# A change to a kernel

A Trainium2 kernel in Tile. Each change is traced through the code before it is run; then its result is given, and at the end why.

## The inputs

From the reference program:

~~~python
kernel_name = 'mk_hybrid_d1_jaxref_r8_64bb93'
~~~

The reference program's inputs, by name, type and shape:

~~~text
L0_attn_a_x: float32 [8, 512, 128]
L0_attn_a_Wq: float32 [128, 128]
L0_attn_a_Wk: float32 [128, 128]
L0_attn_a_Wv: float32 [128, 128]
L0_attn_a_Wb: float32 [16, 128]
L0_attn_a_Wo: float32 [128, 128]
L0_attn_a_conv_q: float32 [128, 4]
L0_attn_a_conv_k: float32 [128, 4]
L0_attn_a_conv_v: float32 [128, 4]
L0_attn_a_o_norm_w: float32 [8]
L0_attn_b_Wq: float32 [128, 128]
L0_attn_b_Wk: float32 [128, 128]
L0_attn_b_Wv: float32 [128, 128]
L0_attn_b_Wo: float32 [128, 128]
L0_attn_b_bo: float32 [128]
L0_ffn_Wg: float32 [128, 8]
L0_ffn_W1: float32 [8, 128, 256]
L0_ffn_W2: float32 [8, 256, 128]
~~~

## The kernel

This version passes the check below. Parts that the changes do not touch are left out, as marked.

~~~python
from contextlib import ExitStack
import concourse.bass as bass
import concourse.tile as tile
from concourse import mybir
from concourse.masks import make_identity
from concourse._compat import with_exitstack
F32 = mybir.dt.float32
BF16 = mybir.dt.bfloat16
I32 = mybir.dt.int32
AF = mybir.ActivationFunctionType
ALU = mybir.AluOpType
AX = mybir.AxisListType
PSUM = bass.MemoryType.PSUM
DRAM = bass.MemoryType.DRAM
P = 128
NH = 16
HD = 8
NB = 8
CH = 64
HB = 4
NE = 8
NF = 256
NBK = 15
V1 = HD + 1
TK = 4
SUB = 4
LANES = 4
LEAD = 4
WTS = 4
GENERAL = 5
SETS = 3
AHEAD = 8
DENSE = ('g6', 'f7', 'g7')
BIG = float(1 << 30)
LN_EPS = 1e-5
ATT_A_EPS = 1e-6
ATT_B_EPS = 1e-5
TABLES = ("exp", "silu", "sqrt")
TABLE_OF = {AF.Exp: "exp", AF.Tanh: "exp", AF.Silu: "silu", AF.Sqrt: "sqrt"}
class Event:
    at = None
class Weaver:
    def __init__(self):
        self.clock = {}
        self.table = None
        self.now, self.on, self.lag = 0.0, None, 0.0
        self.live = []
        self.rank = 0
    def took(self, engine, us, lag=0.1, table=None, lands=0.0):
        start = max(self.clock.get(engine, 0.0), self.now if engine == self.on else self.seen())
        if table and table != self.table:
            self.table = table
            start += 1.3
        self.clock[engine] = start + us
        self.now, self.on, self.lag = start + us + lands, engine, lag
    def seen(self):
        return self.now + self.lag
    def goes_on(self, at):
        if at > self.seen():
            self.now, self.on, self.lag = at, None, 0.0
    def spawn(self, stream, rank=None):
        ended = Event()
        def run():
            yield from stream
            ended.at = self.seen()
        state = self.now, self.on, self.lag
        self.live.append([state, self.rank if rank is None else rank, run(), None])
        return ended
    def run(self):
        def start(one):
            (at, was_on, lag), rank, _, on = one
            if isinstance(on, Event):
                return max(at + lag, on.at), rank
            if on in TABLES:
                loading = 1.3 if on != self.table else 0.0
                return max(at + (lag if was_on != "ACT" else 0.0), self.clock.get("ACT", 0.0)) + loading, rank
            return max(at + (lag if was_on != on else 0.0), self.clock.get(on, 0.0)), rank
        while self.live:
            able = [r for r in self.live if not isinstance(r[3], Event) or r[3].at is not None]
            assert able, "all streams wait"
            one = min(able, key=start)
            self.now, self.on, self.lag = one[0]
            if isinstance(one[3], Event):
                self.goes_on(one[3].at)
            self.rank = one[1]
            try:
                one[3] = next(one[2])
            except StopIteration:
                self.live.remove(one)
            if isinstance(one[3], int):
                one[1], one[3] = one[3], None
            one[0] = self.now, self.on, self.lag
class Slots:
    def __init__(self, weaver, pool, shape, key, n, held=None):
        self.weaver, self.pool, self.shape, self.key, self.held = weaver, pool, shape, key, held
        self.free = [(0.0, i) for i in range(n)]
        self.freed = Event()
        self.taken = {}
    def take(self, name):
        while not self.free:
            yield self.freed
        at, i = min(self.free)
        self.free.remove((at, i))
        self.weaver.goes_on(at)
        if self.held:
            t = self.held[i]
        else:
            t = self.pool.tile(self.shape, F32, tag=f"{self.key}{i}", name=f"{self.key}_{name}")
        self.taken[id(t)] = t, i
        return t
    def give(self, t):
        _, i = self.taken.pop(id(t))
        self.free.append((self.weaver.seen(), i))
        self.freed.at = self.weaver.seen()
        self.freed = Event()
class Timed:
    def __init__(self, weaver, engine, key):
        self.weaver, self.engine, self.key = weaver, engine, key
    def __getattr__(self, op):
        call = getattr(self.engine, op)
        def issue(*args, **kw):
            r = call(*args, **kw)
            self.weaver.took(*duration(self.key, op, args, kw))
            return r
        return issue
def free_size(ap):
    n = 1
    for d in ap.shape[1:]:
        n *= d
    return n
def duration(key, op, args, kw):
    if op == "dma_start":
        return key, 0.4, 0.0, None, 2.6
    if op == "value_load":
        return key, 0.75, 0.0
    if op == "indirect_dma_start":
        return key, 1.3, 0.0, None, 3.0
    if key == "PE":
        if op == "transpose":
            return key, 0.2, 0.15
        return key, max(free_size(args[2]) * 1.95e-3, 0.32), 0.15
    out = args[0] if args else kw["out"]
    n = free_size(out)
    if op == "tensor_reduce":
        n = free_size(args[1])
    if key == "ACT":
        table = TABLE_OF.get(args[2]) if op == "activation" else None
        return key, (0.39 if "bias" in kw else 0.2) + n * 0.76e-3, 0.1, table
    if key == "POOL" and ALU.pow in args:
        return key, 1.05, 0.1
    if key == "POOL":
        return key, 0.15 + n * (1.8e-3 if n > 512 else 2.2e-3), 0.1
    if op == "reciprocal":
        return key, 0.15 + n * 6.5e-3, 0.0
    if op == "bn_stats":
        return key, 0.28, 0.0
    return key, 0.16 + n * 1.04e-3, 0.0
@with_exitstack
def kernel_body(
    ctx: ExitStack,
    tc: tile.TileContext,
    x: bass.AP,
    a_wT: bass.AP,
    a_woT: bass.AP,
    a_conv: bass.AP,
    a_onorm: bass.AP,
    b_wT: bass.AP,
    b_woT: bass.AP,
    b_bo: bass.AP,
    f_wg: bass.AP,
    f_w1: bass.AP,
    f_w2: bass.AP,
    out: bass.AP,
):
    nc = tc.nc
    B, T, D = x.shape
    NCH = T // CH
    ND = NH * HD
    const = ctx.enter_context(tc.tile_pool(name="const", bufs=1))
    dram = ctx.enter_context(tc.tile_pool(name="dram", bufs=2, space=DRAM))
    xp = ctx.enter_context(tc.tile_pool(name="xp", bufs=LEAD + 2))
    work = ctx.enter_context(tc.tile_pool(name="work", bufs=1))
    small = ctx.enter_context(tc.tile_pool(name="small", bufs=1))
    pair = ctx.enter_context(tc.tile_pool(name="pair", bufs=2))
    slots = ctx.enter_context(tc.tile_pool(name="slots", bufs=1))
    ps = ctx.enter_context(tc.tile_pool(name="ps", bufs=1, space=PSUM))
    factors = ps.tile([P, 2, 2, SUB, TK, HD], F32, name="factors")
    weaver = Weaver()
    spawn = weaver.spawn
    pe = Timed(weaver, nc.tensor, "PE")
    dve = Timed(weaver, nc.vector, "DVE")
    act = Timed(weaver, nc.scalar, "ACT")
    pool = Timed(weaver, nc.gpsimd, "POOL")
    sp = Timed(weaver, nc.sync, "SP")
    wa = const.tile([P, 3 * D + NH], F32, name="wa")
    nc.sync.dma_start(wa, a_wT)
    cw = const.tile([P, 3, 4], F32, name="cw")
    nc.scalar.dma_start(cw, a_conv)
    woa = const.tile([P, D], F32, name="woa")
    nc.scalar.dma_start(woa, a_woT)
    onw = const.tile([P, 1], F32, name="onw")
    nc.scalar.dma_start(onw, a_onorm)
    wg = const.tile([P, NE + 1], F32, name="wg")
    nc.scalar.dma_start(wg[:, 0:NE], f_wg)
    nc.vector.memset(wg[:, NE:], 1.0 / D)
    w12 = dram.tile([NE, P, 2 * NF], F32, name="w12", bufs=1)
    wb = const.tile([P, 3 * D], F32, name="wb")
    wob = const.tile([P, D], F32, name="wob")
    bob = const.tile([P, D], F32, name="bob")
    ident = const.tile([P, P], F32, name="ident")
    make_identity(nc, ident)
    centre = const.tile([P, P], F32, name="centre")
    nc.vector.tensor_scalar(centre, ident, 1.0 / D, None, ALU.subtract)
    squares = const.tile([P, D], BF16, name="squares")
    nc.vector.tensor_scalar(woa, woa, onw, None, ALU.mult)
    tri = const.tile([P, P], F32, name="tri")
    nc.gpsimd.memset(tri, 1.0)
    nc.gpsimd.affine_select(
        out=tri, in_=tri, compare_op=ALU.is_ge, fill=0.0, base=0, pattern=[[1, P]], channel_multiplier=-1
    )
    nc.gpsimd.memset(tri[0:CH, CH:P], 0.0)
    hmask = const.tile([P, ND + NH], F32, name="hmask")
    nc.gpsimd.memset(hmask, 1.0)
    for lo, w in ((0, HD), (ND, 1)):
        hm = hmask[:, lo : lo + NH * w].rearrange("p (h e) -> p h e", e=w)
        nc.gpsimd.affine_select(
            out=hm, in_=hm, compare_op=ALU.is_ge, fill=0.0, base=0,
            pattern=[[-HD, NH], [0, w]], channel_multiplier=1,
        )
        nc.gpsimd.affine_select(
            out=hm, in_=hm, compare_op=ALU.is_ge, fill=0.0, base=HD - 1,
            pattern=[[HD, NH], [0, w]], channel_multiplier=-1,
        )
    rank = const.tile([P, HB, NE], F32, name="rank")
    for e in range(NE):
        nc.vector.memset(rank[:, :, e : e + 1], float(NE - e))
    earlier = const.tile([P, P], BF16, name="earlier")
    ones = const.tile([P, P], BF16, name="ones")
    below = const.tile([P, NE + 1, NE], F32, name="below")
    first = const.tile([1, NBK, NE - 1], F32, name="first")
    helds = [const.tile([P, HB + 1, NE], BF16, name=f"held_{i}") for i in range(SETS)]
    rows_by_expert = [
        [dram.tile([NBK * P, D], F32, name=f"{way}_{i}", bufs=1) for way in ("there", "back")]
        for i in range(SETS)
    ]
    def blocks(rows):
        return rows.rearrange("(i p) d -> p i d", p=P)
    mhalf = const.tile([P, HB], F32, name="mhalf")
    nc.gpsimd.memset(mhalf, -0.5)
    wc = const.tile([P, 3, 4, D], F32, name="wc")
    late = const.tile([P, NB, 3], F32, name="late")
    nc.gpsimd.memset(late, 0.0)
    sbd = const.tile([P, NB, ND + NH], F32, name="sbd")
    v1s = [const.tile([P, ND + NH], F32, name=f"v1_{i}") for i in range(3)]
    for i in range(3):
        nc.gpsimd.memset(v1s[i][:, ND:], 1.0)
    def held_in(n, shape, key, pool_=slots):
        return Slots(weaver, pool_, shape, key, n)
    banks = held_in(GENERAL, [P, 512], "s", ps)
    long_banks = held_in(7 - GENERAL, [P, 512], "y", ps)
    ys = held_in(4, [P, NB, CH], "y")
    sts = held_in(2, [P, TK + 1, (SUB + 1) * HD * HD + 16], "st")
    def by_step(t):
        t = t[:, :, 0 : (SUB + 1) * HD * HD]
        return t.rearrange("p i (s m d) -> p s i m d", s=SUB + 1, m=HD)
# ... lines 266 to 271 left out
    qss = held_in(1, [P, (NH + 2) * HD * HD], "qs")
    qTs = held_in(2, [P, P], "qT")
    nds = held_in(2, [P, ND + NH], "nd")
    dns = held_in(2, [P, NH], "dn")
    ups = held_in(1, [P, 2, ND + NH], "up")
    xsTs = held_in(3, [P, HB * P], "xsT")
    hTs = held_in(3, [P, HB * P], "hT")
    ybs = held_in(2, [P, HB, D], "yb")
    xns = held_in(LANES + 1, [P, HB, D], "xn")
    ms = [held_in(3, [P, HB, D], f"m{i}") for i in range(SETS)]
    wts = held_in(SETS * WTS, [P, 2 * NF], "wt")
    ahead = [Slots(weaver, None, None, "ahead", AHEAD, list(range(AHEAD))) for _ in range(SETS)]
    sets = Slots(weaver, None, None, "set", SETS, list(range(SETS)))
    def loading_later_weights():
        for w, by in ((wb, b_wT), (wob, b_woT), (bob, b_bo.to_broadcast([P, D]))):
            yield "SP"
            sp.dma_start(w, by)
        fire("wb")
        zero = yield from ms[0].take("zero")
        yield "POOL"
        pool.memset(zero, 0.0)
        yield "POOL"
        pool.memset(earlier, 1.0)
        nc.gpsimd.affine_select(
            out=earlier, in_=earlier, compare_op=ALU.is_gt, fill=0.0, base=0, pattern=[[1, P]],
            channel_multiplier=-1,
        )
        nc.gpsimd.memset(ones, 1.0)
        nc.gpsimd.memset(below, 0.0)
        for e in range(1, NE + 1):
            nc.gpsimd.memset(below[:, e, 0:e], 1.0)
        for i in range(NBK):
            nc.gpsimd.memset(first[:, i, :], float(P * i))
        for held in helds:
            nc.gpsimd.memset(held[:, HB, :], 0.0)
        for half in range(2):
            es = slice(half * NE // 2, (half + 1) * NE // 2)
            for to, by in [(slice(0, NF), f_w1[es])] + [
                (slice(NF + f * D, NF + (f + 1) * D), f_w2[es, f * P : (f + 1) * P, :])
                for f in range(2)
            ]:
                yield "SP"
                sp.dma_start(w12[es, :, to], by)
                weaver.took("SP", 1.5)
        for xd, _ in rows_by_expert:
            for g in range(0, NBK, 4):
                n = min(4, NBK - g)
                yield "SP"
                sp.dma_start(blocks(xd)[:, g : g + n, :], zero[:, 0:n, :])
                weaver.now -= 2.6
        weaver.now += 2.6
        ms[0].give(zero)
    def weights_of_taps():
        for s in range(3):
            pt = yield from banks.take(f"wa_{s}")
            yield "PE"
            pe.transpose(pt[:, 0:P], wa[:, s * D : (s + 1) * D], ident)
            wT = yield from ys.take(f"wT_{s}")
            wT4 = wT.rearrange("p b t -> p (b t)").rearrange("p (k d) -> p k d", k=4)
            for k in range(4):
                yield "DVE"
                dve.tensor_scalar(wT4[:, k], pt[:, 0:P], cw[:, s, k : k + 1], None, ALU.mult)
            banks.give(pt)
            pt = yield from banks.take(f"wc_{s}")
            yield "PE"
            for k in range(4):
                pe.transpose(pt[:, k * P : (k + 1) * P], wT4[:, k], ident)
            yield "ACT"
            act.copy(wc[:, s].rearrange("p k d -> p (k d)"), pt)
            banks.give(pt)
            ys.give(wT)
    def centred(w, n, name):
        pt = yield from banks.take(f"cw_{name}")
        yield "PE"
        pe.matmul(pt[:, 0:n], centre, w, start=True, stop=True)
        yield "ACT"
        act.copy(w, pt[:, 0:n])
        banks.give(pt)
    xts = {}
    done = {}
    def fired(*key):
        return done.setdefault(key, Event())
    def fire(*key):
        fired(*key).at = weaver.seen()
    def all_of(events):
        for e in events:
            yield e
    def layer_norm(xt, name, tag):
        st = small.tile([P, HB, 6], F32, tag="st" + tag, name=f"st_{name}")
        mv = small.tile([P, HB, 2], F32, tag="mv" + tag, name=f"mv_{name}")
# ... lines 362 to 365 left out
        rs = small.tile([P, 2, HB], F32, tag="rs" + tag, name=f"rs_{name}")
# ... lines 367 to 372 left out
        xn = work.tile([P, HB, D], F32, tag="xn" + tag, name=f"xn_{name}")
# ... lines 374 to 380 left out
    def inverse_deviation(xt, mean, name, tag):
        ss = small.tile([P, HB], F32, tag="ss" + tag, name=f"ss_{name}")
# ... lines 383 to 387 left out
        rs = small.tile([P, HB], F32, tag="rs" + tag, name=f"rs_{name}")
# ... lines 389 to 396 left out
    def transposed(src, dst, name, n=HB):
        pt = yield from banks.take(f"pt_{name}")
        yield "PE"
        for j in range(n):
            pe.transpose(pt[:, j * P : (j + 1) * P], src[:, j, :], ident)
        yield "ACT"
        act.copy(dst[:, 0 : n * P], pt[:, 0 : n * P])
        banks.give(pt)
    def in_units(dram, c, i):
        return dram[:, c * CH : (c + 1) * CH, :].rearrange("(j i) t d -> i t j d", i=2)[i]
    NS = CH // TK
    ready = {}
    resident = []
    def prepare(c):
        n = f"a{c}"
        scr = dram.tile([3, NB, NH * HD, CH], F32, tag="scr", name=f"scr_{c}")
        scb = dram.tile([NB, NH, CH], F32, tag="scb", name=f"scb_{c}")
        xt = xp.tile([P, HB, D], F32, tag="x", name=f"x_{n}")
# ... lines 415 to 419 left out
        xnT = work.tile([P, NB, CH + 3], F32, tag="xnTa", name=f"xnT_{n}")
        pt = yield from banks.take(f"pt_{n}")
        yield "PE"
        for j in range(HB):
            pe.transpose(pt[:, j * P : (j + 1) * P], xn[:, j, :], ident)
        yield "ACT"
        act.copy(xnT[:, :, 0:3], late)
        act.copy(xnT[:, :, 3:], pt.rearrange("p (b t) -> p b t", b=NB))
        banks.give(pt)
        if c + 1 < NCH:
            yield "ACT"
            act.copy(late, xnT[:, :, CH:])
        qk = pair.tile([P, 2, HD, CH], F32, tag="qk", name=f"qk_{c}", bufs=1)
        vv = pair.tile([P, HD, CH], F32, tag="vv", name=f"vv_{c}", bufs=1)
        be = pair.tile([P, CH], F32, tag="be", name=f"be_{c}", bufs=1)
        kq = pair.tile([P, 2, CH, HD], F32, tag="kq", name=f"kq_{c}")
        sq = [pair.tile([P, CH, HD], F32, tag=f"t8{s}", name=f"sq_{c}_{s}", bufs=1) for s in range(2)]
        nrm = pair.tile([P, 2, CH], F32, tag="nrm", name=f"nrm_{c}")
        def beta():
            pb = yield from banks.take(f"pb_{n}")
            bt = yield from ys.take(f"bt_{n}")
            yield "PE"
            pe.matmul(pb[:NH, :], wa[:, 3 * D :], xnT[:, :, 3:], start=True, stop=True)
            yield "exp"
            act.activation(
# ... lines 445 to 452 left out
        def convolved(s):
            yield tapped[0]
            pp = yield from banks.take(f"pp_{n}_{s}")
            for k in range(4):
                yield "PE"
                pe.matmul(
                    pp, wc[:, s, k, :], xnT[:, :, k : k + CH], start=(k == 0), stop=(k == 3)
# ... lines 460 to 480 left out
        def norms(s):
            yield landed[0 if s else 3]
            yield "DVE"
            dve.tensor_reduce(nrm[:, s], sq[s], AX.X, ALU.add)
            yield "DVE"
            dve.tensor_scalar(nrm[:, s], nrm[:, s], ATT_A_EPS * ATT_A_EPS, None, ALU.max)
        of_queries = spawn(norms(0))
        yield from norms(1)
        rk = pair.tile([P, CH], F32, tag="rk", name=f"rk_{c}", bufs=1)
# ... lines 490 to 493 left out
        br = pair.tile([P, CH], F32, tag="br", name=f"br_{c}", bufs=1)
# ... lines 495 to 499 left out
        W = pair.tile([P, CH, 2 * HD], F32, tag="W", name=f"W_{c}")
        dve.tensor_tensor(W[:, :, 0:HD], kn, rk.unsqueeze(2).to_broadcast([P, CH, HD]), ALU.mult)
        yield landed[1]
        yield "DVE"
        dve.tensor_tensor(
            W[:, :, HD:].rearrange("p t m -> p m t"), vv,
            br.unsqueeze(1).to_broadcast([P, HD, CH]), ALU.mult,
        )
        steps = "p (s i) d -> p s i d"
        W4, k4, q4 = (t.rearrange(steps, i=TK) for t in (W, kn, qn))
        W2, k2 = (t.rearrange(steps, i=2) for t in (W, kn))
        NP = CH // 2
        spare = pair.tile([P, CH, HD], F32, tag="t81", name=f"spare_{c}", bufs=1)
        w01 = spare.rearrange("p t d -> p (t d)").rearrange("p (s d) -> p s d", s=NP)
        pr = spare[:, 0:NP]
        kk = pair.tile([P, CH], F32, tag="kk", name=f"kk_{c}", bufs=1)
# ... lines 516 to 520 left out
        dve.tensor_tensor(
            w01, W2[:, :, 0, :], kk[:, 0:NP].unsqueeze(2).to_broadcast([P, NP, 2 * HD]), ALU.mult
        )
        yield "DVE"
        dve.tensor_tensor(W2[:, :, 1, :], W2[:, :, 1, :], w01, ALU.add)
        pr = spare.rearrange("p (s i j) d -> p s i j d", i=2, j=2)
        for i in range(2):
            yield "DVE"
            dve.tensor_tensor(
                pr[:, :, i], k4[:, :, 0:2, :],
                W4[:, :, 2 + i, 0:HD].unsqueeze(2).to_broadcast([P, NS, 2, HD]), ALU.mult,
            )
        kk2 = kk.rearrange("p (s i j) -> p s i j", i=2, j=2)
# ... lines 534 to 536 left out
        for j in range(2):
            yield "DVE"
            dve.tensor_tensor(
                taken, W4[:, :, j, :].unsqueeze(2).to_broadcast([P, NS, 2, 2 * HD]),
                kk2[:, :, :, j].unsqueeze(3).to_broadcast([P, NS, 2, 2 * HD]), ALU.mult,
            )
            yield "DVE"
            dve.tensor_tensor(W4[:, :, 2:4, :], W4[:, :, 2:4, :], taken, ALU.add)
        qks = pair.tile([P, TK, NS], F32, tag="qk0", name=f"qk0_{c}")
        def of_q():
            yield of_queries
            pq = pair.tile([P, CH, HD], F32, tag="t80", name=f"pq_{c}", bufs=1)
            pq = pq.rearrange("p (i s) d -> p i s d", i=TK)
            for to, i, j in ((0, 0, 0), (1, 1, 1), (2, 1, 0), (3, 2, 3)):
                yield "POOL"
                pool.tensor_tensor(pq[:, to], q4[:, :, i, :], k4[:, :, j, :], ALU.mult)
            yield "DVE"
            dve.tensor_reduce(qks, pq, AX.X, ALU.add)
# ... lines 555 to 559 left out
    def preparing():
        tapped.append(spawn(weights_of_taps()))
        for c in range(NCH):
            if c >= 2:
                yield fired("recurred", c - 2)
            if c >= LEAD + 2:
                yield fired("out", c - LEAD - 2)
            yield 10 * c - 15
            yield from prepare(c)
            if c == 0:
                spawn(loading_later_weights(), 5)
                def centring():
                    yield from centred(wg[:, 0:NE], NE, "wg")
                    yield fired("wb")
                    yield from centred(wb, 3 * D, "wb")
                spawn(centring(), 5)
        flat = [wc[:, s].rearrange("p k d -> p (k d)") for s in range(3)]
        for i in range(2):
            t = yield from ys.take(f"w{i}")
            flat.append(t.rearrange("p b t -> p (b t)"))
        t = pair.tile([P, 2, HD, CH], F32, tag="qk", name="wqk", bufs=1)
        flat += [t[:, i].rearrange("p d t -> p (d t)") for i in range(2)]
        for i in range(2):
            t = pair.tile([P, CH, HD], F32, tag=f"t8{i}", name=f"w8{i}", bufs=1)
            flat.append(t.rearrange("p t d -> p (t d)"))
        for e in range(NE):
            yield "SP"
            sp.dma_start(flat[e][:, 0 : 2 * NF], w12[e])
            weaver.now -= 2.6
        weaver.now += 8.0
        yield from all_of([spawn(centred(flat[e][:, 0:NF], NF, f"w1_{e}")) for e in range(NE)])
        resident.extend(flat)
        fire("resident")
    oTs = {}
    def projections(c, g, Wp):
        pj = yield from pjs.take(f"{c}_{g}")
        Wk = factors[:, g % 2, 0]
        def values():
            yield "ACT"
            act.copy(Wk, Wp[:, g * SUB : (g + 1) * SUB, :, 0:HD])
            yield "ACT"
            act.copy(pj[:, :, :, :, HD], Wp[:, g * SUB : (g + 1) * SUB, :, HD:])
        return pj, Wk, spawn(values(), -50)
    def recurring():
        after_ = yield from sts.take("0_0")
        after = by_step(after_)
        nc.vector.memset(after[:, 0, TK], 0.0)
        for c in range(NCH):
            yield 10 * c - 5
# ... lines 609 to 613 left out
            o = pair.tile([P, CH, HD], F32, tag="o", name=f"o_{c}")
# ... lines 615 to 617 left out
            for g in range(NS // SUB):
                s0 = g * SUB
                st, st_ = after, after_
                last = c + 1 == NCH and g + 1 == NS // SUB
                if not last:
                    after_ = yield from sts.take(f"{c}_{g + 1}")
                    after = by_step(after_)
# ... lines 625 to 630 left out
                for s in range(SUB):
                    S = st[:, s, TK]
                    yield "DVE"
                    dve.tensor_tensor(
                        pj[:, s, :, :, 0:HD],
                        S.unsqueeze(1).to_broadcast([P, TK, HD, HD]),
                        Wk[:, s].unsqueeze(2).to_broadcast([P, TK, HD, HD]),
                        ALU.mult,
                    )
# ... lines 640 to 642 left out
                    dve.tensor_tensor(
                        st[:, s, 0:TK],
                        vg[:, s].unsqueeze(3).to_broadcast([P, TK, HD, HD]),
                        knp[:, s0 + s].unsqueeze(2).to_broadcast([P, TK, HD, HD]),
                        ALU.mult,
                    )
                    terms = st[:, s].rearrange("p i m d -> p m d i")
                    yield "DVE"
                    if s + 1 < SUB or last:
                        dve.tensor_reduce(st[:, s + 1, TK], terms, AX.X, ALU.add)
                    else:
# ... lines 654 to 658 left out
                ):
                    def keep():
                        weaver.goes_on(weaver.now + 2.0)
                        if c > 0:
                            yield fired("vn", c - 1)
                        if not vns:
                            vns.append(pair.tile([P, NS, TK, HD], F32, tag="vn", name=f"vn_{c}", bufs=1))
                        yield "ACT"
                        act.copy(vns[0][:, s0 : s0 + SUB], vg)
                    kept = spawn(keep())
                    if copied is not None:
                        yield "POOL"
                        pool.tensor_copy(st[:, SUB, TK], copied[:, 0, TK])
                    def output(i):
                        po = yield from pos.take(f"{c}_{g}_{i}")
                        for j in range(2):
                            yield "POOL"
                            pool.tensor_tensor(
                                po[:, j], st[:, i : i + SUB, TK],
                                qnp[:, s0 : s0 + SUB, 2 * i + j, :].unsqueeze(2)
                                .to_broadcast([P, SUB, HD, HD]),
                                ALU.mult,
# ... lines 681 to 689 left out
                    sts.give(st_)
                summed.append(spawn(outputs(), -50))
            fire("recurred", c)
            fire("tail", c)
            spawn(ending(c, vns, o, op, nrm, qk, summed), -99)
    def ending(c, vns, o, op, nrm, qk, summed):
        by = [qk[:, i].unsqueeze(2).to_broadcast([P, NS, HD]) for i in range(TK)]
        yield from all_of(summed)
        if c > 0:
            yield fired("delta", c - 1)
        vn = vns[0]
        oc = pair.tile([P, NS, TK, HD], F32, tag="so", name=f"oc_{c}", bufs=1)
        yield "DVE"
        dve.tensor_tensor(
            oc[:, :, 0:2, :], vn[:, :, 0:2, :],
            qk[:, 0:2].rearrange("p i s -> p s i").unsqueeze(3).to_broadcast([P, NS, 2, HD]),
            ALU.mult,
        )
# ... lines 708 to 713 left out
        so = pair.tile([P, CH, HD], F32, tag="so", name=f"so_{c}", bufs=1)
        yield "ACT"
        act.activation(so, o, AF.Square)
        rms = pair.tile([P, CH], F32, tag="rms", name=f"rms_{c}", bufs=1)
# ... lines 718 to 724 left out
        on = pair.tile([P, HD, CH], F32, tag="so", name=f"on_{c}", bufs=1)
# ... lines 726 to 730 left out
        sco = dram.tile([NB, NH * HD, CH], F32, tag="sco", name=f"sco_{c}")
        yield "SP"
        sp.dma_start(sco.rearrange("b (h m) t -> (b h) m t", m=HD), on)
        oT = work.tile([P, NB, CH], F32, tag="oT", name=f"oT_{c}", bufs=2)
# ... lines 735 to 738 left out
    def all_experts(xt, xnT, wk, hots, name, tag, m_):
        cb = small.tile([P, HB, NE], F32, tag="base" + tag, name=f"cb_{name}")
# ... lines 741 to 748 left out
        scw = dram.tile([NE, HB * P], F32, tag="scw", name=f"scw_{name}")
        def spread():
# ... lines 751 to 753 left out
            cT = small.tile([HB * NE, P], F32, tag="cT", name=f"cT_{name}", bufs=2)
# ... lines 755 to 783 left out
        py = yield from long_banks.take(f"py_{name}")
# ... lines 785 to 797 left out
            def second(i=i, e=e, f=f, ph=ph, hT=hT, before=summed):
                yield "ACT"
                act.activation(hT, ph, AF.Relu)
                banks.give(ph)
                if before:
                    yield before
                yield "PE"
                pe.matmul(
                    py, resident[e][:, NF + f * D : NF + (f + 1) * D], hT,
                    start=(i == 0), stop=(i == 2 * NE - 1),
                )
                hTs.give(hT)
# ... lines 810 to 815 left out
        long_banks.give(py)
        pt = yield from banks.take(f"pty_{name}")
        yield "PE"
        for j in range(HB):
            pe.transpose(pt[:, j * P : (j + 1) * P], yT[:, j, :], ident)
        m_.give(yT)
        yield "DVE"
        dve.tensor_tensor(xt, xt, pt.rearrange("p (b d) -> p b d", b=HB), ALU.add)
        banks.give(pt)
    def moe(xt, name, tag):
        xnT_ = yield from xns.take(f"xnT_{name}")
# ... lines 827 to 832 left out
        pl = yield from long_banks.take(f"pl_{name}")
        yield "PE"
        for j in range(HB):
            pe.matmul(
                pl[:, j * (NE + 1) : (j + 1) * (NE + 1)], xnT[:, j * P : (j + 1) * P], wg,
                start=True, stop=True,
            )
        shape = [P, HB, NE]
        def tl(key):
            return small.tile(shape, F32, tag=key + tag, name=f"{key}_{name}")
        def row(key):
            return small.tile([P, HB], F32, tag=key + tag, name=f"{key}_{name}")
        def over_experts(r):
            return r.unsqueeze(2).to_broadcast(shape)
        lg = pl[:, 0 : HB * (NE + 1)].rearrange("p (b e) -> p b e", b=HB)[:, :, 0:NE]
        mean = small.tile([P, HB], F32, tag="mean" + tag, name=f"mean_{name}")
# ... lines 849 to 851 left out
        def deviation(tag=tag):
            scales["rs"] = yield from inverse_deviation(xt, mean, name, tag)
        scaling = spawn(deviation())
        hots = small.tile([P, 2, HB, NE], F32, tag="hots" + tag, name=f"hots_{name}")
        def first_of_largest(p, k):
            m, hot = row(f"m{k}"), hots[:, k]
            yield "DVE"
            dve.tensor_reduce(m, p, AX.X, ALU.max)
            dve.tensor_tensor(hot, p, over_experts(m), ALU.is_ge)
            dve.tensor_tensor(hot, hot, rank, ALU.mult)
            r = row(f"r{k}")
            yield "DVE"
            dve.tensor_reduce(r, hot, AX.X, ALU.max)
            dve.tensor_tensor(hot, hot, over_experts(r), ALU.is_equal)
            return m
# ... lines 867 to 870 left out
        m2 = yield from first_of_largest(lg2, 1)
        dense = fired("resident").at is not None and name in DENSE
        if not dense:
            xns.give(xnT_)
            yield "DVE"
            dve.tensor_tensor(held[:, 0:HB, :], hots[:, 0], hots[:, 1], ALU.add)
        wk = small.tile([P, 2, HB], F32, tag="wk" + tag, name=f"wk_{name}")
        def relative():
# ... lines 879 to 887 left out
            yield "DVE"
            dve.scalar_tensor_tensor(wk[:, 0], p2, 1.0, p2, ALU.add, ALU.max)
            dve.reciprocal(wk[:, 0], wk[:, 0])
            dve.tensor_tensor(wk[:, 1], p2, wk[:, 0], ALU.mult)
            dve.tensor_tensor(wk, wk, rs.unsqueeze(1).to_broadcast([P, 2, HB]), ALU.mult)
        if dense:
            yield from relative()
# ... lines 895 to 899 left out
        def count():
            yield "PE"
            pe.matmul(pc, earlier, held, start=True, stop=False)
            for b in range(HB):
                pe.matmul(
                    pc[:, b + 1 :, :], ones, held[:, b : b + 1, :].to_broadcast([P, HB - b, NE]),
                    start=False, stop=(b == HB - 1),
                )
        def weigh():
            yield from relative()
            shift = small.tile([P, 2, HB], F32, tag="shift" + tag, name=f"shift_{name}")
            dve.scalar_tensor_tensor(
                shift, wk, -1.0, mean.unsqueeze(1).to_broadcast([P, 2, HB]), ALU.mult, ALU.mult
            )
            for k in range(2):
                xw = yield from m_.take(f"xw_{name}_{k}")
                xws.append(xw)
                for j in range(HB):
                    yield "ACT"
# ... lines 919 to 927 left out
        up = small.tile([P, NE], F32, tag="up" + tag, name=f"up_{name}")
        yield "DVE"
        dve.tensor_scalar(up, pc[:, HB, :], P / 2 - 0.5, BIG, ALU.add, ALU.add)
        upto = small.tile([P, NE + 1, NE], F32, tag="upto", name=f"upto_{name}", bufs=2)
        dve.scalar_tensor_tensor(
            upto, up.unsqueeze(1).to_broadcast([P, NE + 1, NE]), -BIG, below, ALU.add, ALU.mult
        )
        off = small.tile([P, NE + 1], F32, tag="off" + tag, name=f"off_{name}")
# ... lines 936 to 938 left out
        dve.tensor_tensor(
            base, pc[:, 0:HB, :], off[:, 0:NE].unsqueeze(1).to_broadcast(shape), ALU.add
        )
        long_banks.give(pl)
        dve.tensor_tensor(hots, hots, base.unsqueeze(1).to_broadcast([P, 2, HB, NE]), ALU.mult)
        rowf = small.tile([P, 2 * HB], F32, tag="rowf" + tag, name=f"rowf_{name}")
        dve.tensor_reduce(rowf, hots.rearrange("p k b e -> p (k b) e"), AX.X, ALU.add)
        rows = small.tile([P, 2 * HB], I32, tag="rows" + tag, name=f"rows_{name}")
        loaded, turns = {}, {}
        def weights():
            ended = small.tile([1, NBK, NE - 1], F32, tag="ended" + tag, name=f"ended_{name}")
            ef = small.tile([1, NBK], F32, tag="ef" + tag, name=f"ef_{name}")
            ei = small.tile([1, NBK], I32, tag="ei" + tag, name=f"ei_{name}")
            yield "DVE"
            dve.tensor_tensor(
                ended, first, off[0:1, 1:NE].unsqueeze(1).to_broadcast([1, NBK, NE - 1]), ALU.is_ge
            )
            dve.tensor_reduce(ef, ended, AX.X, ALU.add)
# ... lines 957 to 973 left out
        for k in range(2):
            for at in range(HB):
                yield fired("weighed", name, k, at)
                yield "POOL"
                sent = pool.indirect_dma_start(
                    out=xd,
                    out_offset=bass.IndirectOffsetOnAxis(ap=rows[:, k * HB + at : k * HB + at + 1], axis=0),
                    in_=xws[k][:, at, :], in_offset=None,
                )
                tc.declare_no_dep(sent.ins, group=f"sent_{name}", reason="different rows")
                tc.add_to_no_dep_group(f"sent_{name}", sent.ins)
                nc.gpsimd.engine_nop()
                there = weaver.now
                weaver.now -= 3.0
# ... lines 988 to 990 left out
        weaver.now = there
        xsTs_ = {}
        def sorted_rows(g):
            n = min(4, NBK - g)
            xs = yield from m_.take(f"xs_{name}_{g}")
            yield "SP"
            sp.dma_start(xs[:, 0:n, :], blocks(xd)[:, g : g + n, :])
            xsT = yield from xsTs.take(f"{name}_{g}")
            yield from transposed(xs, xsT, f"{name}_{g}", n)
            m_.give(xs)
            xsTs_[g] = xsT
        turned = {g: spawn(sorted_rows(g)) for g in (0, 4)}
        stored = []
        for g in range(0, NBK, 4):
            n = min(4, NBK - g)
            yield turned[g]
            xsT = xsTs_[g]
            py = yield from long_banks.take(f"py_{name}_{g}")
            def pair_of(h, m):
                for j in range(m):
                    yield fired("loaded", name, g + h + j)
                ph = yield from banks.take(f"ph_{name}_{g}_{h}")
                yield "PE"
                for j in range(m):
                    for f in range(2):
                        at = (2 * j + f) * P
                        pe.matmul(
                            ph[:, at : at + P], loaded[g + h + j][:, f * P : (f + 1) * P],
                            xsT[:, (h + j) * P : (h + j + 1) * P], start=True, stop=True,
                        )
                hT = yield from hTs.take(f"{name}_{g}_{h}")
                yield "ACT"
                act.activation(hT[:, 0 : 2 * m * P], ph[:, 0 : 2 * m * P], AF.Relu)
                banks.give(ph)
                yield "PE"
                for j in range(m):
                    for f in range(2):
                        at = (2 * j + f) * P
                        pe.matmul(
                            py[:, (h + j) * P : (h + j + 1) * P], hT[:, at : at + P],
                            loaded[g + h + j][:, NF + f * D : NF + (f + 1) * D],
                            start=(f == 0), stop=(f == 1),
                        )
                hTs.give(hT)
                for j in range(m):
                    wts.give(loaded[g + h + j])
                    ahead[own].give(turns[g + h + j])
            pairs = [spawn(pair_of(h, min(2, n - h))) for h in range(0, n, 2)]
            yield from all_of(pairs)
            xsTs.give(xsT)
            if g + 8 < NBK:
                turned[g + 8] = spawn(sorted_rows(g + 8))
            def put(g=g, n=n, py=py):
                yb = yield from ybs.take(f"{name}_{g}")
                yield "ACT"
                act.copy(yb[:, 0:n, :], py[:, 0 : n * P].rearrange("p (b d) -> p b d", b=n))
                long_banks.give(py)
                yield "SP"
                sp.dma_start(blocks(yd)[:, g : g + n, :], yb[:, 0:n, :])
                ybs.give(yb)
            stored.append(spawn(put()))
        yield from all_of(stored)
        for k in range(2):
            g = yield from m_.take(f"g_{name}_{k}")
            for at in range(HB):
                yield "POOL"
                pool.indirect_dma_start(
                    out=g[:, at, :], out_offset=None, in_=yd,
                    in_offset=bass.IndirectOffsetOnAxis(ap=rows[:, k * HB + at : k * HB + at + 1], axis=0),
                )
                back = weaver.now
                weaver.now -= 3.0
            def add(g=g, back=back):
                weaver.goes_on(back)
                yield "DVE"
                dve.tensor_tensor(xt, xt, g, ALU.add)
                m_.give(g)
# ... lines 1068 to 1070 left out
    def add_projected(xt, lhsT, w, name):
        po = yield from banks.take(f"po_{name}")
        yield "PE"
        for j in range(HB):
            pe.matmul(po[:, j * D : (j + 1) * D], lhsT[:, j], w, start=True, stop=True)
        yield "DVE"
        dve.tensor_tensor(xt, xt, po.rearrange("p (b d) -> p b d", b=HB), ALU.add)
        banks.give(po)
    def attend(c, j, xnT, rs, nrs, att):
# ... lines 1080 to 1083 left out
        pp = yield from banks.take(f"pp_{n}")
        yield "PE"
        pe.matmul(pp[:, 0 : 3 * D], xnT[:, j * P : (j + 1) * P], wb, start=True, stop=True)
        yield "ACT"
        act.activation(mn, pp[:, 0 : 2 * D], AF.Relu, scale=nrs[:, j : j + 1])
# ... lines 1089 to 1098 left out
        pool.tensor_tensor(
            kv,
            ph[:, D:].rearrange("p (h d) -> p h d", d=HD).unsqueeze(2)
            .to_broadcast([P, NH, HD, HD]),
            v1[:, 0:ND].rearrange("p (h e) -> p h e", e=HD).unsqueeze(3)
            .to_broadcast([P, NH, HD, HD]),
            ALU.mult,
# ... lines 1106 to 1110 left out
        def by_q(g):
            pc = yield from banks.take(f"pc_{n}_{g}")
            yield "PE"
            pe.matmul(pc, tri, kvf[:, g * 512 : (g + 1) * 512], start=True, stop=True)
            yield "DVE"
            dve.tensor_tensor(
                qs[:, g * 512 : (g + 1) * 512].rearrange("p (h e d) -> p h e d", h=nh, e=HD),
                pc.rearrange("p (h e d) -> p h e d", h=nh, e=HD),
                q[:, g * nh : (g + 1) * nh].unsqueeze(2).to_broadcast([P, nh, HD, HD]),
                ALU.mult,
            )
            banks.give(pc)
        def by_q_itself():
            pk = yield from banks.take(f"pk_{n}")
            yield "PE"
            pe.matmul(pk[:, 0:D], tri, ph[:, D:], start=True, stop=True)
            yield "DVE"
            dve.tensor_tensor(qs[:, 1024:], pk[:, 0:D], ph[:, 0:D], ALU.mult)
            banks.give(pk)
        def turn():
            yield from transposed(ph.rearrange("p (i d) -> p i d", i=2), qT, f"q_{n}", 1)
# ... lines 1132 to 1144 left out
        if c > 0:
            yield turned
            yield fired("state", c - 1, j)
            pS = yield from banks.take(f"pS_{n}")
            yield "PE"
            for i in range(2):
                pe.matmul(
                    pS[i * CH : (i + 1) * CH, 0 : ND + NH], qT[:, i * CH : (i + 1) * CH],
                    sbd[:, 2 * j + i, :], start=True, stop=True,
                )
            qTs.give(qT)
# ... lines 1156 to 1161 left out
        else:
            yield "DVE"
            dve.scalar_tensor_tensor(dn, nd[:, ND:], ATT_B_EPS, nd[:, ND:], ALU.add, ALU.max)
        yield "DVE"
        dve.reciprocal(dn, dn)
        dve.tensor_tensor(
            att[:, j, :].rearrange("p (h d) -> p h d", d=HD),
            nd[:, 0:ND].rearrange("p (h d) -> p h d", d=HD),
            dn.unsqueeze(2).to_broadcast([P, NH, HD]), ALU.mult,
        )
        nds.give(nd)
        dns.give(dn)
        def keep():
            if c + 1 < NCH:
                sb = sbd[:, 2 * j : 2 * j + 2, :]
                up = sb if c == 0 else (yield from ups.take(n))
                for i in range(2):
                    rows = slice(i * CH, (i + 1) * CH)
                    pu = yield from banks.take(f"pu_{n}_{i}")
                    yield "PE"
                    pe.matmul(
                        pu[:, 0 : ND + NH], ph[rows, D:], v1[rows], start=True, stop=True
                    )
                    yield "DVE"
# ... lines 1186 to 1195 left out
    def linear_attention(c, xt, tag):
# ... lines 1197 to 1200 left out
        pm = yield from banks.take(f"pm_{n}")
        yield "PE"
        for j in range(HB):
            pe.matmul(
                pm[:, j : j + 1], xnT[:, j * P : (j + 1) * P], wg[:, NE:], start=True, stop=True
            )
        mean = small.tile([P, HB], F32, tag="mean" + tag, name=f"mean_{n}")
# ... lines 1208 to 1211 left out
        nrs = small.tile([P, HB], F32, tag="nrs" + tag, name=f"nrs_{n}")
        yield "DVE"
        dve.tensor_scalar(nrs, rs, -1.0, None, ALU.mult)
        def biased():
            yield "POOL"
            pool.tensor_tensor(xt, xt, bob.unsqueeze(1).to_broadcast([P, HB, D]), ALU.add)
        bias = spawn(biased())
        att = yield from xns.take(f"att_{n}")
        yield from all_of([spawn(attend(c, j, xnT, rs, nrs, att)) for j in range(HB)])
        yield from transposed(att, xnT, f"t_{n}")
        xns.give(att)
        yield bias
        yield from add_projected(xt, xnT_, wob, n)
        xns.give(xnT_)
    def layers(lane):
        for c in range(lane, NCH, LANES):
            tag = "ABCD"[lane]
            yield 10 * c
            yield fired("delta", c)
            xt = xts[c]
            yield from add_projected(xt, oTs[c], woa, f"a{c}")
            fire("added", c)
            yield from moe(xt, f"f{c}", tag)
            yield from linear_attention(c, xt, tag)
            yield from moe(xt, f"g{c}", tag)
            yield "SP"
            for i in range(2):
                sp.dma_start(in_units(out, c, i), xt[i * CH : (i + 1) * CH])
            fire("out", c)
    with tc.manual_schedule():
        spawn(preparing(), NCH)
        spawn(recurring(), NCH + 1)
        for lane in range(LANES):
            spawn(layers(lane), lane)
        weaver.run()
_OUTS = [((8, 512, 128), "float32")]
def kernel(**inputs):
    import numpy as _np
    import concourse.bacc as _bacc
    import concourse.tile as _tile
    from concourse import mybir as _mybir
    from concourse.bass_utils import run_bass_kernel_spmd as _run
    g = {k: _np.asarray(v) for k, v in inputs.items()}
    a, b, f = "L0_attn_a_", "L0_attn_b_", "L0_ffn_"
    laid = {
        "x": g[a + "x"],
        "a_wT": _np.concatenate([g[a + n].T for n in ("Wq", "Wk", "Wv", "Wb")], axis=1),
        "a_woT": g[a + "Wo"].T,
        "a_conv": _np.concatenate([g[a + n] for n in ("conv_q", "conv_k", "conv_v")], axis=1),
        "a_onorm": _np.tile(g[a + "o_norm_w"], NH)[:, None],
        "b_wT": _np.concatenate([g[b + n].T for n in ("Wq", "Wk", "Wv")], axis=1),
        "b_woT": g[b + "Wo"].T,
        "b_bo": g[b + "bo"][None, :],
        "f_wg": g[f + "Wg"],
        "f_w1": g[f + "W1"],
        "f_w2": g[f + "W2"],
    }
    nc = _bacc.Bacc("TRN2", target_bir_lowering=False, num_devices=1)
    arrays, args = {}, []
    for name, v in laid.items():
        v = _np.ascontiguousarray(v)
        arrays[f"in_{name}_dram"] = v
        args.append(nc.dram_tensor(f"in_{name}_dram", v.shape, _mybir.dt.from_np(v.dtype), kind="ExternalInput").ap())
    for i, (shape, dtype) in enumerate(_OUTS):
        dt = _mybir.dt.from_np(_np.dtype(dtype))
        args.append(nc.dram_tensor(f"out_{i}_dram", shape, dt, kind="ExternalOutput").ap())
    with _tile.TileContext(nc) as tc:
        kernel_body(tc, *args)
    r = _run(nc, [arrays], core_ids=[0])
    return r.results[0]["out_0_dram"]
~~~

## The check

Each version is built for the chip and then run in the instruction-level simulator with its race detector on. The run must end, and the outputs must be finite and agree with the reference within bounds. A version can fail by a data race, a semaphore race, a deadlock, NaN or inf, wrong values, a read of memory that it has not written, or a refusal by the build. The simulator fills memory that was never written with NaN and refuses most reads of bytes that still belong to an earlier tile. Tile gives a tile its slot at its first write; tiles of one tag take their slots in the order in which the code first writes them, while other ready work may be reordered; a deadlock over slots is found when the kernel is built.

## Change 1, to the kernel above

~~~diff
--- before.py
+++ after.py
@@ -30,6 +30,7 @@
 GENERAL = 5
 SETS = 3
 AHEAD = 8
+BUSY = 0.7
 DENSE = ('g6', 'f7', 'g7')
 BIG = float(1 << 30)
 LN_EPS = 1e-5
@@ -46,6 +47,7 @@
         self.now, self.on, self.lag = 0.0, None, 0.0
         self.live = []
         self.rank = 0
+        self.waiting = None
     def took(self, engine, us, lag=0.1, table=None, lands=0.0):
         start = max(self.clock.get(engine, 0.0), self.now if engine == self.on else self.seen())
         if table and table != self.table:
@@ -79,6 +81,8 @@
             able = [r for r in self.live if not isinstance(r[3], Event) or r[3].at is not None]
             assert able, "all streams wait"
             one = min(able, key=start)
+            if one[3] == "PE" and self.waiting:
+                self.waiting(start(one)[0] - self.clock.get("PE", 0.0))
             self.now, self.on, self.lag = one[0]
             if isinstance(one[3], Event):
                 self.goes_on(one[3].at)
@@ -138,7 +142,7 @@
     if key == "PE":
         if op == "transpose":
             return key, 0.2, 0.15
-        return key, max(free_size(args[2]) * 1.95e-3, 0.32), 0.15
+        return key, max(free_size(args[2]) * 1.75e-3, 0.27), 0.15
     out = args[0] if args else kw["out"]
     n = free_size(out)
     if op == "tensor_reduce":
@@ -1238,6 +1242,22 @@
             for i in range(2):
                 sp.dma_start(in_units(out, c, i), xt[i * CH : (i + 1) * CH])
             fire("out", c)
+    def keep_busy(gap):
+        if gap < 0.6 or not banks.free:
+            return
+        at, i = min(banks.free)
+        gap -= max(0.0, at - weaver.clock.get("PE", 0.0))
+        n = int(BUSY * gap / 0.22)
+        if n > 0:
+            banks.free.remove((at, i))
+            pt = ps.tile([P, 4, P], F32, tag=f"s{i}", name="busy")
+            for _ in range(n):
+                nc.tensor.matmul(
+                    pt, ones, ones.unsqueeze(1).to_broadcast([P, 4, P]), start=True, stop=True
+                )
+            weaver.clock["PE"] = max(weaver.clock.get("PE", 0.0), at) + 0.22 * n
+            banks.free.append((weaver.clock["PE"], i))
+    weaver.waiting = keep_busy
     with tc.manual_schedule():
         spawn(preparing(), NCH)
         spawn(recurring(), NCH + 1)
~~~

### Trace

1. The diff, hunk by hunk.
- `BUSY = 0.7`: a new Python constant.
- `Weaver.__init__`: a new attribute `waiting = None`.
- `Weaver.run`: before a stream that yielded "PE" resumes, `self.waiting(gap)` is called with the modelled start minus the modelled PE clock.
- `duration`: modelled matmul time goes from 1.95e-3 per column, floor 0.32, to 1.75e-3, floor 0.27. It touches the order of emission only.
- `keep_busy`: takes a free entry of `banks`, makes a PSUM tile of tag `s{i}`, shape [P, 4, P] F32, and issues n matmuls whose both operands are `ones`. Then it advances the PE clock and returns the entry.
- `weaver.waiting = keep_busy`, set before `weaver.run()`.

2. The model change in `duration`. It changes which stream `min(able, key=start)` picks. Emission stays consistent per stream, because a stream resumes only after its yielded Event has `at` set, and slots are handed out only after `give`. No tile's bytes move. This hunk only reorders streams along paths those Events already allow.

3. Legality of the new matmul. The output is [P, 4, P] F32, which is 512 fp32 per partition = 2048 bytes, one bank. The stationary operand `ones` is [128, 128] BF16. The moving operand is `ones.unsqueeze(1)` broadcast to [128, 4, 128], 512 columns with a zero step. The Trainium skill limits a matmul to 512 output columns in one bank, and this meets that. Both operands are BF16 and the result is fp32 in PSUM. Nothing is refused on this account.

4. PSUM space. `factors` is 2*2*4*4*8 = 512 fp32, one bank. Tags `s0`..`s4` and `y0`,`y1` give seven more, eight in all. The busy tile reuses tag `s{i}` at the same 2 KiB size, so no new bank is asked for.

5. Does the busy tile overwrite a live bank? `banks.free` holds only indices whose last user has called `give`, and every use of that tile is emitted before `give`. A stream about to resume and write a bank of `banks` took that bank in `take` before yielding "PE", so its index is absent from `free`. The busy tile is a newer tile of the same tag, so its first write waits for the older one's readers. `keep_busy` runs without yielding, so the entry is removed and appended with no stream in between. A stream waiting on `freed` implies `free` is empty, and then `not banks.free` returns. The suspicion closes here.

6. Each busy matmul has `start=True, stop=True`. That clears has_written bits of one whole bank, and no other tile lives in that bank. Successive matmuls overwrite the same output on one engine, in issue order. No open accumulation group shares the bank, since groups such as `pp` hold their own index until `give`.

7. Who writes `ones`, and when? `ones = const.tile([P, P], BF16, name="ones")` sits in the setup with no memset next to it. The only printed writer is `nc.gpsimd.memset(ones, 1.0)` inside `loading_later_weights`. That generator is spawned in `preparing` under `if c == 0:`, after `yield from prepare(c)` has returned for c = 0. The original reader, `count()` in `moe`, comes much later. The new reader runs at any PE wait. Does one with a long enough gap come before the memset?

8. First trips. `preparing` first runs `tapped.append(spawn(weights_of_taps()))`, with stream state now = 0.0, lag = 0.0. `weights_of_taps` takes bank s0 and yields "PE". If that is its first resumption, start = 0.0 and clock PE = 0.0, so gap = 0 and `keep_busy` returns. The transpose sets clock PE to 0.2.

9. Next in the same stream: four "DVE" yields, each `tensor_scalar` of 128 columns, 0.16 + 0.133 = 0.293 us. The first starts no earlier than 0.2 + 0.15 = 0.35, so the fourth ends at 0.35 + 1.17 = 1.52 or later. It then gives s0, takes another bank, and yields "PE". If no other stream has used PE, start is at least 1.52 against clock 0.2: gap = 1.32 >= 0.6. Four entries remain free, some with at = 0.0, so gap stays 1.32. n = int(0.7 * 1.32 / 0.22) = int(4.2) = 4. Four matmuls reading `ones` are emitted.

10. Could another stream fill the PE meanwhile? The other early PE user is `prepare(0)`, whose transposes need x loaded; a `dma_start` is modelled at 0.4 + 2.6 = 3.0 us plus the layer norm. If its transposes came first, they would themselves meet a gap of more than 3 us against clock 0.2 and fire `keep_busy` just the same. The lanes' layers wait on `fired("delta", c)`, and `recurring` has no PE use yet. So some early gap over 0.6 is certain.

11. Could `loading_later_weights` run before that? It is spawned only once `prepare(0)` ends. `prepare(0)` runs `yield from norms(1)`, whose `yield landed[0 if s else 3]` waits on work of the convolutions; `convolved` begins `yield tapped[0]`, the end of `weights_of_taps`. How `landed` is filled is left out, but the x transposes in `prepare(0)` are printed and alone precede the spawn, with the x load before them. The memset of `ones` is therefore emitted after the first busy matmuls.

12. What does a read ahead of the write do? `tc.manual_schedule()` is used and the code issues the read first, so dependency tracking finds no earlier writer of `ones` to wait for; the later memset is only ordered after the reader. The tile has no slot yet, as a slot comes with the first write. The bytes under `ones` are unwritten. The product goes only to the busy tile, which nobody reads, so the outputs would not be corrupted. The read of unwritten memory itself is the fault.

13. Later trips. Once the memset has been emitted, the same matmuls read 1.0 and wait on it, which is harmless: after g6 or during the experts, each adds PE time only.

14. Weighing. Bank use, shapes and slot order hold. The one fault is certain on the modelled order: `ones` read by the busy matmuls before `nc.gpsimd.memset(ones, 1.0)`. The forecast is failure by a read of memory never written; a build-time refusal of a slotless tile would be the same fault met earlier, and is less likely to be labelled otherwise.

Verdict before the run: it reads memory that it has not written, or goes out of bounds (chance of passing: 5 in 100).

### Result

The version read memory that it had not written, or went out of bounds.

~~~text
RuntimeError: Attempt to read data for sbuf tensor ones_123 (id: 21) accessed memory that's uninitialized
~~~

## Trying a fix

Steps 7 to 12 found this fault: `ones_123` in the message is the tile `ones`, which `keep_busy` reads before its memset in `loading_later_weights`. A repair must fill `ones` before `weaver.run()`; the setup, beside its allocation, precedes every possible gap.

~~~diff
--- before.py
+++ after.py
@@ -241,4 +241,5 @@
     earlier = const.tile([P, P], BF16, name="earlier")
     ones = const.tile([P, P], BF16, name="ones")
+    nc.gpsimd.memset(ones, 1.0)
     below = const.tile([P, NE + 1, NE], F32, name="below")
     first = const.tile([1, NBK, NE - 1], F32, name="first")
@@ -301,5 +302,4 @@
             channel_multiplier=-1,
         )
-        nc.gpsimd.memset(ones, 1.0)
         nc.gpsimd.memset(below, 0.0)
         for e in range(1, NE + 1):
~~~

The memset now stands before any stream runs, so every busy matmul and `count()` has an earlier writer to wait for. The tile, its size and its value stay the same, and no PSUM bank is added. Removing the later memset also avoids a second write that would wait for busy reads. The remaining risk is a second fault hidden so far, in the reordered streams or in the reuse of the `s` banks; steps 5 and 6 argue against the latter. Chance of passing: 88 in 100.

The patched version passed the check.

The run confirms that an earlier memset of `ones` removes the refused read and that no second fault followed; the patched version was not run on a chip. The patch cures the fault and gives up no part of the change. "A repair must fill `ones` before `weaver.run()`" is too strong: the write need only be emitted before the first busy matmul, so `keep_busy` could also hold back until then. Neither hunk was tested alone.

## Why change 1 failed

The deciding rule is that a tile's write has to stand before its first read in emission order, since Tile takes its dependencies from that order; the code shows the order and the message confirms it. Before the change, the only printed read of `ones` was in `count()`, inside `moe`, after `fired("delta", c)`.

On a chip (not run) the garbage product goes only to the `busy` tile, which nothing printed reads, so only the checker objects.

The trace in hindsight. The forecast was right, by the real cause. Step 7 raised it, and steps 9 and 11 decided it; the recount of step 9 gives the same gap of 1.32 and 4 matmuls. One sentence of step 5 is false: a stream waiting on `freed` does not imply that `free` is empty, because `give` appends the entry and the waiter resumes only later, so `keep_busy` can borrow that entry in between. This is harmless, since the entry is returned before any stream runs and only its free time moves. Two claims about the `duration` hunk are too strong: step 1's "It touches the order of emission only" and step 2's "No tile's bytes move". The modelled times also decide which slot `min(self.free)` hands out in `take`, and they can decide `dense`, which asks whether `fired("resident").at` is set yet. Neither bears on this failure. The result settles the doubt left in step 14, whether the build would refuse a tile read before its first write: the build finished and the simulator stopped at the read. The message does not name the matmul; the first burst is the likely one. Steps 10 and 11 rested partly on left-out lines, for the load of x and for `landed`; the message bears out the order that they infer. Step 5's claim that each bank's uses precede its `give` also covers streams whose bodies are partly left out; the patched version keeps the same borrowing of banks, and it passed.

To carry over. When filler work is hooked into a scheduler, find the first moment it can fire and check that every operand it reads, constants included, is written in code emitted before that moment.
